# A change to a kernel

A Trainium2 kernel in raw Bass. Each change is traced through the code before it is run; then its result is given, and at the end why.

## The inputs

From the reference program:

~~~python
kernel_name = 'mk_flamingo_gated_d4_seqx_r8_5355d6'
~~~

The reference program's inputs, by name, type and shape:

~~~text
x: float32 [2, 256, 512]
ctx_4096: float32 [2, 512, 512]
g_xattn: float32 [4]
g_ffn: float32 [4]
L0_xattn_Wq: float32 [512, 4096]
L0_xattn_Wk: float32 [512, 512]
L0_xattn_Wv: float32 [512, 512]
L0_xattn_Wo: float32 [4096, 512]
L0_ffn_W_org: float32 [512, 512]
L0_ffn_lora_down: float32 [8, 512, 64]
L0_ffn_lora_up: float32 [8, 64, 512]
L0_ffn_lora_keys: float32 [8, 128]
L0_ffn_Wq: float32 [128, 512]
L1_xattn_Wq: float32 [1536, 512]
L1_xattn_Wk: float32 [384, 512]
L1_xattn_Wv: float32 [384, 512]
L1_xattn_Wo: float32 [512, 1536]
L1_ffn_route_w: float32 [8, 512]
L1_ffn_A: float32 [8, 16, 512]
L1_ffn_Bw: float32 [8, 512, 16]
L2_xattn_Wq: float32 [512, 512]
L2_xattn_Wk: float32 [512, 128]
L2_xattn_Wv: float32 [512, 128]
L2_xattn_Wo: float32 [512, 512]
L2_ffn_gate_w: float32 [1376, 512]
L2_ffn_up_w: float32 [1376, 512]
L2_ffn_down_w: float32 [512, 1376]
L2_ffn_gate_a: float32 [16, 512]
L2_ffn_gate_b: float32 [1376, 16]
L2_ffn_up_a: float32 [16, 512]
L2_ffn_up_b: float32 [1376, 16]
L2_ffn_down_a: float32 [16, 1376]
L2_ffn_down_b: float32 [512, 16]
L3_xattn_x1_scale: float32 [1]
L3_xattn_x1_zp: float32 [1]
L3_xattn_x2_scale: float32 [1]
L3_xattn_x2_zp: float32 [1]
L3_ffn_w_gate: float32 [1376, 512]
L3_ffn_w_up: float32 [1376, 512]
L3_ffn_w_down: float32 [512, 1376]
~~~

## The kernel

This version passes the check below. Parts that the changes do not touch are left out, as marked.

~~~python
from contextlib import ExitStack
import concourse.bass as bass
from concourse import mybir
ALU = mybir.AluOpType
ACT = mybir.ActivationFunctionType
AX = mybir.AxisListType
F32 = mybir.dt.float32
F32R = mybir.dt.float32r
BF16 = mybir.dt.bfloat16
U32 = mybir.dt.uint32
P = 128
D = 512
KT = D // P
B = 2
ROWS = 512
RT = ROWS // P
# ... lines 17 to 21 left out
FH = 1376
FT = -(-FH // P)
FPAD = FT * P
QCH = 3 * FT
MXB = 32
NQ = D // MXB
RNE = 1.5 * 2.0 ** 23
# ... lines 29 to 31 left out
class Count:
    def __init__(self, sem):
        self.sem, self.n, self.it, self.per = sem, 0, None, 0
    def enter(self, it, per):
        self.it, self.per, self.base, self.n = it, per, self.n, 0
    def leave(self, trips):
        assert self.n == self.per, (self.sem, self.n, self.per)
        self.n, self.it = self.base + trips * self.per, None
    def at(self, n):
        return n if self.it is None else self.it * self.per + (self.base + n)
    def inc(self, instruction):
        instruction.then_inc(self.sem, 1)
        self.n += 1
        return self.n
    def wait(self, engine, n=None):
        engine.wait_ge(self.sem, self.at(self.n if n is None else n))
class Attention:
    def __init__(self, tag, heads, kv, hd):
        self.tag, self.heads, self.kv, self.hd = tag, heads, kv, hd
        self.g = heads // kv
        self.items = 4 * self.g
        self.scale = float(hd) ** -0.5
        self.pairs = self.items // 2
# ... lines 55 to 61 left out
        self.steps = [(n, inner.get(n), last.get(n)) for n in range(self.items + 3)]
        self.tail = [("O", self.g - 1, r) for r in range(RT)]
        order = [("Q", 0, 0)] + [j for _, *both in self.steps for j in both if j] + self.tail
        self.place = {j: i + 1 for i, j in enumerate(order)}
        self.jobs = len(order)
        self.stream = [("k", 0), ("v", 0), ("q", 0), ("q", 1)]
# ... lines 68 to 73 stand in the diff
AHEAD = 3
def build(nc, t, out):
    with ExitStack() as ctx:
        sems = {}
        def sem(name):
            if name not in sems:
                sems[name] = ctx.enter_context(nc.semaphore(name))
            return sems[name]
# ... lines 82 to 87 stand in the diff
        x = sb("x", [P, RT, D])
        xn = sb("xn", [P, RT, D])
        xT = sb("xT", [P, 2, KT, ROWS], F32R)
# ... lines 91 to 97 left out
        one = sb("one", [P, 1])
        dve_seq = Count(sem("dve_seq"))
# ... lines 100 to 102 left out
        with ExitStack() as grp:
# ... lines 104 to 110 left out
            prob = sb("prob", [P, 3, S], F32, grp)
            pT = sb("pT", [P, 2, 2, VT, ROWS // B], F32R, grp)
            oT = sb("oT", [P, 2, 2, ROWS], F32R, grp)
# ... lines 114 to 119 stand in the diff
            ctxraw = sb("ctxraw", [P, KT, B * CTX], F32, grp)
        with ExitStack() as grp:
            sb("kept", [P, 10, 512], F32, grp)
# ... lines 123 to 144 left out
        with ExitStack() as grp:
# ... lines 146 to 158 left out
            with ExitStack() as g2:
                l2wkv = sb("l2wkv", [P, 2, KT, 2 * P], F32R, g2)
                l2wkv_raw = sb("l2wkv_raw", [P, KT, 2 * P], F32, g2)
# ... lines 162 to 168 stand in the diff
        identb = sb("identb", [P, P], BF16)
        amax = sb("amax", [P, 64])
        minv = sb("minv", [P, 64])
        mscale = sb("mscale", [P, 3, 64], BF16)
        sz = sb("sz", [P, 4])
        inv = sb("inv", [P, 2])
        zc = sb("zc", [P, 4])
        q2b = sb("q2b", [P, 2 * KT, D], BF16)
        q1b = sb("q1b", [P, RT, D], BF16)
# ... lines 178 to 185 stand in the diff
            f2gb = sb("f2gb", [32, 2, 2, P], F32, grp)
            f2a_raw = sb("f2a_raw", [P, KT, 32], F32, grp)
            f2a = sb("f2a", [P, 2, KT, 32], F32R, grp)
# ... lines 189 to 196 left out
        with ExitStack() as grp:
# ... lines 198 to 208 left out
            hqT = sb("hqT", [P, FT, P], BF16, grp)
        block = ctx.enter_context(nc.Block())
        def layer_done(v, counter, value):
            v.wait_ge(counter, value)
            v.sem_inc(sem("layer_done"), 1)
        def add_to_x(r, b, gate, counter):
            nc.vector.scalar_tensor_tensor(x[:, r, :], bank(b), tg[:, gate:gate + 1], x[:, r, :],
                                           ALU.mult, ALU.add).then_inc(counter, 1)
        def ln_dve(v, s):
# ... lines 218 to 221 left out
            for r in range(RT):
                dve_seq.inc(nc.vector.bn_stats(stat[:, r, :], x[:, r, :]))
            dve_seq.wait(v)
            for r in range(RT):
                dve_seq.inc(nc.vector.bn_aggr(mv[:, r, :], stat[:, r, :]))
            dve_seq.wait(v)
            nc.vector.tensor_scalar(vare[:], mv[:, :, 1], 1e-5, None, ALU.add).then_inc(sem("ln_var"), 1)
            v.wait_ge(sem("ln_rstd"), s + 1)
            for r in range(RT):
                nc.vector.tensor_scalar(xn[:, r, :], x[:, r, :], mv[:, r, 0:1], rstd[:, r:r + 1],
                                        ALU.subtract, ALU.mult).then_inc(sem("rows_ready"), 1)
# ... lines 233 to 253 left out
        def turn_dve(v, u):
            for r in range(RT):
                v.wait_ge(sem("xT_hi"), RT * u + r + 1)
                nc.vector.tensor_tensor(xT[:, LO, :, r * P:(r + 1) * P],
# ... lines 258 to 263 stand in the diff
                    "rden": 2 * A.g, "turned": A.items, "pT_hi": A.items, "pT": A.items,
                    "pv": A.pairs, "oT_hi": A.pairs, "oT": A.pairs, "w_full": A.jobs, "q_hi": A.g,
                    "w": A.jobs}
        credit = {"kv": "vector", "w": "vector", "kv_full": "tensor", "w_full": "tensor", "split": "gpsimd"}
        def at(it, A, name, n):
            before = A0.kv * att_per(A0)["raw" if name.startswith("raw") else name] if A is A1 else 0
            return it * att_per(A)[name] + (before + n + (name in credit))
        def credits(engine, name, A):
            for n, by in credit.items():
                if by == name and A is A0:
                    engine.sem_inc(sem(f"att_{n}"), 1)
        def att_total(A):
            return at(A.kv - 1, A, "w", A.jobs)
        def over_heads(engine, A, stream, between=None):
            stream(0, range(AHEAD))
            if between:
                between()
            with engine.Fori(0, A.kv - 1) as it:
                stream(it, range(AHEAD, len(A.stream)))
                stream(it + 1, range(AHEAD))
# ... lines 284 to 292 stand in the diff
                        sp.wait_ge(s["split"], at(it, A, "split", 0))
                    if w in "kv":
                        sp.dma_start(raw[:, j % 2, 0:KT * A.hd], t[f"{A.tag}_w{w}"][it]).then_inc(s[f"raw{j % 2}"], 16)
                    elif w == "q":
                        sp.dma_start(raw[:, j % 2, 0:KT * A.hd],
                                     t[f"{A.tag}_wq"][it * A.g + h]).then_inc(s[f"raw{j % 2}"], 16)
# ... lines 299 to 308 stand in the diff
                    if w in "kv":
                        dst, src = wkv[:, j, :, 0:KT * A.hd], raw[:, j % 2, 0:KT * A.hd]
                        g.wait_ge(s["kv_full"], at(it, A, "kv_full", 0))
# ... lines 312 to 317 left out
                    g.wait_ge(s[f"raw{j % 2}"], at(it, A, "raw", 16 * (j // 2 + 1)))
                    nc.gpsimd.tensor_tensor(dst[:, HI], src, one[0:src.shape[0], :].to_broadcast(src.shape),
                                            ALU.mult).then_inc(s["split_hi"], 1)
# ... lines 321 to 326 stand in the diff
            hd = A.hd
            credits(pe, "tensor", A)
            def project(w, it, c, b):
# ... lines 330 to 336 left out
            def keys(it, c):
                if c == 0:
                    pe.wait_ge(s["split"], at(it, A, "split", 1))
                    pe.wait_ge(s["kv"], at(it, A, "kv", 0))
                project(0, it, c, c)
            def work(it, job, b=7):
                kind, h, r = job
                if b == 7:
                    pe.wait_ge(s["w"], at(it, A, "w", A.place[job] - 1))
                if kind == "Q":
# ... lines 347 to 360 left out
            def values(it):
                pe.wait_ge(s["split"], at(it, A, "split", 2))
                for c in range(3):
                    pe.wait_ge(s["kv"], at(it, A, "kv", c + 1))
# ... lines 365 to 372 left out
            def head(it, ahead):
                def wait(name, n):
                    pe.wait_ge(s[name], at(it, A, name, n))
                for n, inner, job in A.steps:
                    if n < A.items:
# ... lines 378 to 392 left out
                    if 2 <= n < A.items + 2:
                        m = n - 2
                        wait("exps", m + 1)
                        if m == 0:
                            wait("kv", 6)
# ... lines 398 to 403 left out
                    if 4 <= n < A.items + 3 and n % 2 == 0:
# ... lines 405 to 418 left out
                    if ahead and n >= A.items:
                        keys(it + 1, n - A.items)
                for job in A.tail:
                    work(it, job, TAIL_BANKS[job[2]])
                if ahead:
                    values(it + 1)
            if A is A0:
# ... lines 426 to 437 left out
            with pe.Fori(0, A.kv - 1) as it:
                head(it, True)
            head(A.kv - 1, False)
# ... lines 441 to 452 left out
        def att_act(a, A):
# ... lines 454 to 470 left out
            def head(it, ahead):
                def wait(name, n):
                    a.wait_ge(s[name], at(it, A, name, n))
                for n, inner, job in A.steps:
                    if 2 <= n < A.items + 2:
# ... lines 476 to 481 left out
                    if n < A.items:
# ... lines 483 to 488 left out
                    if 4 <= n < A.items + 3 and n % 2 == 0:
# ... lines 490 to 496 left out
                    if ahead and n >= A.items:
                        keys_or_values(it + 1, n - A.items, n - A.items + 1)
                if ahead:
# ... lines 500 to 503 left out
            with a.Fori(0, A.kv - 1) as it:
                head(it, True)
            head(A.kv - 1, False)
        def turned_p(m, part):
            return pT[:, (m // 2) % 2, part, :, (m % 2) * P:(m % 2 + 1) * P].rearrange("p (a j) c -> p a j c", a=2)
        def att_dve(v, A, gate):
            s = {n: sem(f"att_{n}") for n in att_per(A)}
            hd = A.hd
            def keys_or_values(it, c, his):
# ... lines 513 to 515 left out
                nc.vector.tensor_tensor(to, src, hi.bitcast(F32), ALU.subtract).then_inc(s["kv"], 1)
            def work(it, job, b=7):
                kind, h, r = job
                if kind == "O":
# ... lines 520 to 522 left out
                    nc.vector.scalar_tensor_tensor(x[:, r, :], bank(b), rden[:, RT * h + r:RT * h + r + 1], x[:, r, :],
                                                   ALU.mult, ALU.add).then_inc(s["w"], 1)
                    return
                v.wait_ge(s["q_hi"], at(it, A, "q_hi", h + 1))
                nc.vector.scalar_tensor_tensor(qT[0:hd, h % 2, LO, :], bank(7, 512, hd), A.scale,
                                               qT[0:hd, h % 2, HI, :].bitcast(F32), ALU.mult,
                                               ALU.subtract).then_inc(s["w"], 1)
            def values(it):
# ... lines 531 to 536 stand in the diff
                for n, inner, job in A.steps:
                    if n < A.items:
                        wait("scores", n + 1)
                        sc = ps[:, 2 * (n % 2):2 * (n % 2) + 2, :].rearrange("p a c -> p (a c)")
                        nc.vector.tensor_reduce(nmax[:, n:n + 1], sc[:, 0:S], AX.X, ALU.max,
# ... lines 542 to 544 left out
                    if n % RT == 0 and RT <= n <= A.items:
# ... lines 546 to 549 left out
                        nc.vector.tensor_scalar(rden[:, n - RT:n], rden[:, n - RT:n], tg[:, gate:gate + 1], None,
                                                ALU.mult).then_inc(s["rden"], 1)
                    if 2 <= n < A.items + 2:
# ... lines 553 to 555 left out
                        nc.vector.tensor_tensor(to, ps[:, 4:6, 0:S // 2].rearrange("p a (j c) -> p a j c", j=3),
                                                hi, ALU.subtract).then_inc(s["pT"], 1)
                    if 4 <= n < A.items + 3 and n % 2 == 0:
                        q = (n - 4) // 2
                        h, b = divmod(q, B)
                        wait("oT_hi", q + 1)
                        nc.vector.tensor_tensor(oT[0:hd, h % 2, LO, b * 256:(b + 1) * 256], bank(6, 256, hd),
                                                oT[0:hd, h % 2, HI, b * 256:(b + 1) * 256].bitcast(F32),
# ... lines 564 to 570 stand in the diff
                if ahead:
                    values(it + 1)
            for c in range(3):
                keys_or_values(0, c, c + 1)
            values(0)
            with v.Fori(0, A.kv - 1) as it:
                head(it, True)
            head(A.kv - 1, False)
# ... lines 579 to 641 left out
        def mlp0_dve(v):
            v.wait_ge(sem("xT_hi"), RT * 2)
            nc.vector.tensor_reduce(msum[:], xTf[:].rearrange("p k (b n) -> p k b n", b=B), AX.X,
                                    ALU.add).then_inc(sem("f0_msum"), 1)
            v.wait_ge(sem("f0_small"), 2)
            nc.vector.tensor_reduce(soft[:, 8:9], bank(1, 8, B), AX.X, ALU.max,
                                    negate=True).then_inc(sem("f0_nmax"), 1)
            v.wait_ge(sem("f0_exp"), 1)
            dve_seq.inc(nc.vector.reciprocal(soft[:, 10:11], soft[:, 9:10]))
            dve_seq.wait(v)
            nc.vector.tensor_scalar(coef[:], soft[:, 0:8], soft[:, 10:11], None, ALU.mult).then_inc(sem("f0_coef"), 1)
# ... lines 653 to 658 left out
            for k in range(KT):
                v.wait_ge(sem("f0_h"), k + 1)
                for b in range(B):
                    nc.vector.tensor_scalar(hT[:, k, b * 256:(b + 1) * 256], ps[:, k, b * 256:(b + 1) * 256],
                                            spread[:, k, b:b + 1], None, ALU.mult).then_inc(sem("f0_hT"), 1)
# ... lines 664 to 691 left out
        def mlp1_dve(v):
            for e in range(8):
                last = nc.vector.memset(order8[:, e:e + 1], float(8 - e))
            dve_seq.inc(last)
            logits = ps[:, 4:8, P:P + 8]
            v.wait_ge(sem("f1_h"), 1)
            dve_seq.inc(nc.vector.tensor_reduce(top[:], logits, AX.X, ALU.max))
            dve_seq.wait(v)
            dve_seq.inc(nc.vector.tensor_tensor(hit[:], logits, top[:].to_broadcast([P, RT, 8]), ALU.is_equal))
            dve_seq.wait(v)
            dve_seq.inc(nc.vector.tensor_tensor(hit[:], hit[:], order8[:].unsqueeze(1).to_broadcast([P, RT, 8]),
                                                ALU.mult))
            dve_seq.wait(v)
            dve_seq.inc(nc.vector.tensor_reduce(best[:], hit[:], AX.X, ALU.max))
            dve_seq.wait(v)
            dve_seq.inc(nc.vector.tensor_tensor(hit[:], hit[:], best[:].to_broadcast([P, RT, 8]), ALU.is_equal))
            dve_seq.wait(v)
            dve_seq.inc(nc.vector.tensor_tensor(hit[:], hit[:], top[:].to_broadcast([P, RT, 8]), ALU.mult))
            dve_seq.wait(v)
            for r in range(RT):
                nc.vector.tensor_tensor(wh[:, r, :].rearrange("p (e n) -> p e n", e=8),
                                        ps[:, 4 + r, 0:P].rearrange("p (e n) -> p e n", e=8),
                                        hit[:, r, :].unsqueeze(2).to_broadcast([P, 8, 16]),
                                        ALU.mult).then_inc(sem("f1_wh"), 1)
# ... lines 716 to 743 left out
        def att2_weights_pool(g):
            for n, (to, src) in enumerate(((l2wkv, l2wkv_raw), (l2wq, l2wq_raw))):
                g.wait_ge(sem("l2_w_hi"), n + 1)
                nc.gpsimd.tensor_tensor(to[:, LO], src[:], to[:, HI].bitcast(F32),
                                        ALU.subtract).then_inc(sem("l2_w_lo"), 1)
# ... lines 749 to 972 left out
        def att2_kv_dve(v):
            for c in range(4):
                v.wait_ge(sem("l2_kv_hi"), c + 1)
                nc.vector.tensor_tensor(rounded(krow[:, 2 * c:2 * c + 2, :, 2 * L2D:3 * L2D]), kv_part(c, 0),
                                        krow[:, 2 * c:2 * c + 2, :, 0:L2D], ALU.subtract).then_inc(sem("l2_kv"), 1)
        def att2_dve(v):
            for r in range(RT):
                v.wait_ge(sem("l2_qrow_hi"), 2 * (r + 1))
                nc.vector.scalar_tensor_tensor(rounded(q_slots(r, 1).rearrange("p c a n -> p (c a) n")),
# ... lines 982 to 984 left out
                                               ALU.mult, ALU.subtract).then_inc(sem("l2_qrow"), 1)
            def shift(n):
# ... lines 987 to 990 left out
                nc.vector.tensor_reduce(qrow[:, r, 2 * g + p, at_:at_ + 1], bank(n % 2), AX.X, ALU.max,
                                        negate=True).then_inc(sem("l2_nmax"), 1)
            def rows(g):
# ... lines 994 to 997 left out
                nc.vector.tensor_tensor(
                    xn[:, :, g * 64:(g + 1) * 64].rearrange("p r (c n) -> p r c n", c=4),
                    bank(6).rearrange("p (r c n) -> p r c n", r=RT, c=4)[:, :, :, 0:L2D],
                    rden2[:].rearrange("p (r c) -> p r c", r=RT).unsqueeze(3).to_broadcast([P, RT, 4, L2D]),
                    ALU.mult).then_inc(sem("l2_rows"), 1)
# ... lines 1003 to 1014 left out
            v.sem_inc(sem("rows_ready"), RT)
        def att2_out_dve(v):
            for r in range(RT):
# ... lines 1018 to 1028 stand in the diff
                dve_seq.inc(ins)
                dve_seq.wait(v)
            step(nc.vector.tensor_reduce(amax[:, 0:nb], blocks(src), AX.X, ALU.max, apply_absolute_value=True))
            step(nc.vector.tensor_scalar(amax[:, 0:nb], amax[:, 0:nb], 2.0 ** -100, None, ALU.max))
            dve_seq.inc(nc.vector.tensor_scalar(minv[:, 0:nb].bitcast(U32), amax[:, 0:nb].bitcast(U32), EXP, EXP,
                                                ALU.bitwise_and, ALU.bitwise_xor))
            step(nc.vector.tensor_scalar(amax[:, 0:nb].bitcast(U32), amax[:, 0:nb].bitcast(U32), EXP, None,
                                         ALU.bitwise_and))
            dve_seq.inc(nc.vector.tensor_scalar(mscale[:, slot, 0:nb], amax[:, 0:nb], 0.25, None, ALU.mult))
            step(nc.vector.scalar_tensor_tensor(blocks(y), blocks(src), 2.0, per_block(minv[:, 0:nb]), ALU.mult,
                                                ALU.mult))
            step(nc.vector.tensor_scalar(a.bitcast(U32), y.bitcast(U32), EXP, None, ALU.bitwise_and))
            return nc.vector.tensor_scalar(a, a, 1.0, RNE * 2.0 ** -mbits, ALU.max, ALU.mult)
        def mx_round(engine, q, y, a, seq, waits):
            seq.inc(engine.tensor_tensor(y, y, a, ALU.add))
            seq.wait(waits)
            return engine.tensor_tensor(q, y, a, ALU.subtract)
        def mx_finish(v, q, mbits, slot=0):
            top = (2.0 - 2.0 ** -mbits) * 4.0
            dve_seq.inc(nc.vector.tensor_scalar(q, q, top, -top, ALU.min, ALU.max))
# ... lines 1049 to 1055 stand in the diff
                for count, per in counts:
                    count.enter(i, 2 * per)
                body(i * 2 + first if first else i * 2, 0)
                body(i * 2 + (first + 1), 1)
            for count, per in counts:
                count.leave(trips)
            for j in range(first + 2 * trips, FT):
                body(j, j % 2)
        def loop_rest(engine, body, counts=()):
            trips = (FT - 3) // 2
            with engine.Fori(0, trips) as i:
                for count, per in counts:
                    count.enter(i, 2 * per)
                body(i * 2 + 1, 1)
                body(i * 2 + 2, 0)
            for count, per in counts:
                count.leave(trips)
            for j in range(2 * trips + 1, FT):
                body(j, j % 2)
        W_COLS = {"wg": (0, 2 * D), "wd": (2 * D, 3 * D + 16)}
        def mlp2_sp(sp):
            sp.wait_ge(sem("layer_done"), 5)
            sp.dma_start(f2a_raw[:], t["f2_a"].rearrange("(k p) n -> p k n", p=P)).then_inc(sem("f2_a"), 16)
            sp.dma_start(f2db[:], t["f2_db"]).then_inc(sem("f2_db"), 16)
            sp.dma_start(sz[:], t["l3_sz"].partition_broadcast(P)).then_inc(sem("l3_sz"), 16)
# ... lines 1081 to 1089 stand in the diff
            body(0, 0)
            body(1, 1)
            sp.dma_start(ctxn[:], t["ctx"].rearrange("(c p) n -> p c n", p=P)).then_inc(sem("l3_ctx"), 16)
            loop_tiles(sp, body, first=2)
        def slot_loads(j):
            return (j >> 1) * 16 + 16
        def mlp2_pool(g):
            g.wait_ge(sem("layer_done"), 5)
            nc.gpsimd.memset(identb[:], 0.0).then_inc(sem("constb"), 1)
            nc.gpsimd.memset(onesb[:], 1.0).then_inc(sem("constb"), 1)
            g.wait_ge(sem("constb"), 2)
# ... lines 1101 to 1132 stand in the diff
            pe.wait_ge(sem("xT_lo"), 4 * RT)
            for r in range(RT):
                nc.tensor.matmul(bank(r), zeros[:, 0:P], zeros[:], start=True, stop=False)
# ... lines 1136 to 1143 left out
            def gate_up(j, slot):
                pe.wait_ge(sem(f"f2_gb{slot}"), slot_loads(j))
                pe.wait_ge(sem("f2_wg"), j + 1)
                for w in range(2):
                    if not (isinstance(j, int) and j == 0):
# ... lines 1149 to 1155 left out
            def down_tile(j, slot, last_tile=False):
# ... lines 1157 to 1163 left out
                    last = nc.tensor.matmul(bank(6, 512, 16), f2w[:, slot, wp, 3 * D:3 * D + 16],
                                            f2h[:, slot, hp, :], start=False,
                                            stop=(last_tile and (wp, hp) == PAIRS[-1]))
# ... lines 1167 to 1173 stand in the diff
                                                   w3q[:, slot, w, k * P:(k + 1) * P], identb[:])
                    last.then_inc(sem("m3_turned"), 1)
            pe.wait_ge(sem("constb"), 3)
            gate_up(0, 0)
            with pe.Fori(0, FT // 2) as i:
# ... lines 1179 to 1184 left out
            down_tile(FT - 1, 0, last_tile=True)
            turn_weights(FT - 1, 0)
# ... lines 1187 to 1194 left out
        def mlp2_loop_act(a):
            a.wait_ge(sem("f2_aT_full"), 1)
            nc.scalar.activation(f2aT[:], bank(7, 512, 32), ACT.Copy).then_inc(sem("f2_aT"), 1)
            a.sem_inc(sem("m3_wT"), 1)
# ... lines 1199 to 1201 left out
            def split_hi(part, n, slot):
                lo, hi = W_COLS[part]
                a.wait_ge(sem(f"f2_raw{slot}"), slot_loads(n))
                if not (isinstance(n, int) and n < 2):
# ... lines 1206 to 1211 left out
            def body(j, slot):
                more = not (isinstance(j, int) and j + 2 >= FT)
# ... lines 1214 to 1216 left out
                if not (isinstance(j, int) and j == FT - 1):
# ... lines 1218 to 1220 left out
                for w in range(3):
                    a.wait_ge(sem("m3_turned"), j * 3 + (w + 1))
# ... lines 1223 to 1228 left out
                    nc.scalar.activation(dst, src, ACT.Copy).then_inc(sem("m3_wT"), 1)
# ... lines 1230 to 1235 left out
            loop_tiles(a, body, ahead=2)
            a.wait_ge(sem("f2_down"), FT + 2)
            nc.scalar.activation(f2daT[:], bank(6, 512, 16), ACT.Copy).then_inc(sem("f2_daT"), 1)
        def mlp2_split_dve(v):
            v.wait_ge(sem("f2_a_hi"), 1)
            nc.vector.memset(zeros[:].bitcast(F32), 0.0)
            nc.vector.tensor_tensor(f2a[:, LO], f2a_raw[:], f2a[:, HI].bitcast(F32),
                                    ALU.subtract).then_inc(sem("f2_a_split"), 1)
        def consts3_dve(v):
            v.wait_ge(sem("l3_sz"), 16)
            two = sz[:].rearrange("p (a b) -> p a b", b=2)
            dve_seq.inc(nc.vector.reciprocal(inv[:], two[:, :, 0]))
            dve_seq.inc(nc.vector.tensor_scalar(zc[:, 0:2], two[:, :, 1], -1.0, 128.0, ALU.mult, ALU.add))
            dve_seq.inc(nc.vector.tensor_tensor(zc[:, 2:3], sz[:, 0:1], sz[:, 2:3], ALU.mult))
            dve_seq.wait(v)
# ... lines 1251 to 1272 stand in the diff
                                               ALU.mult).then_inc(sem("f2_g"), 1)
                v.wait_ge(sem("f2_g"), j + 1)
                v.wait_ge(sem("f2_up"), j + 1)
                nc.vector.scalar_tensor_tensor(fh[:], fs[:], 0.5, bank(5), ALU.mult,
                                               ALU.mult).then_inc(sem("f2_h"), 1)
# ... lines 1278 to 1298 stand in the diff
                    last = nc.tensor.matmul(bank(4 + b), onesb[:], q2b[:, KT * b + k, :], start=(k == 0),
                                            stop=(k == KT - 1))
                last.then_inc(sem("l3_col"), 1)
# ... lines 1302 to 1307 left out
            for r in range(RT):
# ... lines 1309 to 1311 left out
                for k in range(KT):
                    last = nc.tensor.matmul(bank(out_banks[r]), q1T[:, k, r * P:(r + 1) * P],
                                            q2b[:, KT * (r // 2) + k, :], start=(k == 0), stop=(k == KT - 1))
# ... lines 1315 to 1321 left out
        def att3_dve(v):
            for b in range(B):
                v.wait_ge(sem("l3_col"), b + 1)
                nc.vector.tensor_scalar(colc[:, b, :], bank(4 + b), zc[:, 0:1], None,
                                        ALU.mult).then_inc(sem("l3_colc"), 1)
            v.wait_ge(sem("rows_ready"), RT * 8)
            dve_seq.inc(nc.vector.tensor_scalar(xn[:], xn[:], inv[:, 0:1], sz[:, 1:2], ALU.mult, ALU.add))
            dve_seq.wait(v)
            dve_seq.inc(nc.vector.tensor_scalar(xn[:], xn[:], 0.0, 255.0, ALU.max, ALU.min))
            dve_seq.wait(v)
            nc.vector.tensor_scalar(q1b[:], xn[:], RNE, RNE + 128.0, ALU.add, ALU.subtract).then_inc(sem("l3_q1"), 1)
            v.wait_ge(sem("l3_q1"), 1)
            dve_seq.inc(nc.vector.tensor_reduce(rowc[:], q1b[:], AX.X, ALU.add))
            dve_seq.wait(v)
            dve_seq.inc(nc.vector.tensor_scalar(rowc[:], rowc[:], zc[:, 1:2], zc[:, 3:4], ALU.mult, ALU.add))
            v.wait_ge(sem("l3_colc"), 2)
            for r in range(RT):
                v.wait_ge(sem("l3_out"), r + 1)
                dve_seq.wait(v)
                dve_seq.inc(nc.vector.tensor_tensor(lin[:], bank(out_banks[r]), colc[:, r // 2, :], ALU.add))
                dve_seq.wait(v)
                dve_seq.inc(nc.vector.tensor_scalar(lin[:], lin[:], rowc[:, r:r + 1], zc[:, 2:3], ALU.add, ALU.mult))
                dve_seq.wait(v)
                dve_seq.inc(nc.vector.tensor_tensor(x[:, r, :], lin[:], x[:, r, :], ALU.add))
# ... lines 1346 to 1348 left out
        def mlp3_pe(pe):
# ... lines 1350 to 1366 left out
            pe.wait_ge(sem("m3_wT"), 3 * FT + 1)
            gate_up(0)
            gate_up(1)
            for r in range(RT):
# ... lines 1371 to 1375 left out
                for j in range(FT):
# ... lines 1377 to 1380 left out
                for j in range(FT):
                    last = nc.tensor.matmul(bank(7), hqT[:, j, :], wdT[:, j, :], start=(j == 0), stop=(j == FT - 1))
                last.then_inc(sem("m3_out"), 1)
        def mlp3_act(a):
# ... lines 1385 to 1390 left out
            for r in range(RT):
# ... lines 1392 to 1395 left out
                for b, lo, hi in ((6, 0, 8), (7, 8, FT)):
# ... lines 1397 to 1399 left out
        def mlp3_pool(g):
            rounding = Count(sem("m3_hrounding"))
            for r in range(RT - 1):
# ... lines 1403 to 1405 left out
                mx_round(nc.gpsimd, hq[:, r % 2], mx2_t[:, r % 2], mx2_a[:, r % 2], rounding,
                         g).then_inc(sem("m3_hrounded"), 1)
        def mlp3_dve(v):
            v.wait_ge(sem("b_turned"), RT)
            def quantise_rows(r):
                v.wait_ge(sem("rows_ready"), RT * 9)
                dve_seq.inc(mx_scale(v, xn[:, r, :], 3, mx3_t[:], mx3_a[:], 2))
                dve_seq.wait(v)
                dve_seq.inc(mx_round(nc.vector, q1b[:, r, :], mx3_t[:], mx3_a[:], dve_seq, v))
                dve_seq.wait(v)
                mx_finish(v, q1b[:, r, :], 3, 2).then_inc(sem("m3_xq"), 1)
            def hidden(r):
                v.wait_ge(sem("m3_e"), r + 1)
                nc.vector.scalar_tensor_tensor(me[:], me[:], 1.0, flat(0), ALU.add,
                                               ALU.mult).then_inc(sem("m3_g"), 1)
                v.wait_ge(sem("m3_g"), r + 1)
                v.wait_ge(sem("m3_up"), r + 1)
                nc.vector.scalar_tensor_tensor(mh[:], me[:], 0.5, flat(3), ALU.mult,
                                               ALU.mult).then_inc(sem("m3_h"), 1)
# ... lines 1425 to 1427 left out
                mx_scale(v, mh[:], 3, mx2_t[:, r % 2], mx2_a[:, r % 2], r % 2).then_inc(sem("m3_hscaled"), 1)
            def quantised(r):
                if r < RT - 1:
                    v.wait_ge(sem("m3_hrounded"), r + 1)
                else:
                    v.wait_ge(sem("m3_hscaled"), RT)
                    v.wait_ge(sem("m3_hturned"), r - 1)
                    dve_seq.inc(mx_round(nc.vector, hq[:, r % 2], mx2_t[:, r % 2], mx2_a[:, r % 2], dve_seq, v))
                    dve_seq.wait(v)
                mx_finish(v, hq[:, r % 2], 3, r % 2).then_inc(sem("m3_hq"), 1)
            def add(r):
# ... lines 1439 to 1443 left out
            for r in range(RT):
# ... lines 1445 to 1447 left out
                if r:
                    add(r - 1)
            add(RT - 1)
            layer_done(v, sem("m3_added"), RT)
        @block.sync
        def _(sp):
# ... lines 1454 to 1458 left out
            att_sp(sp, A0)
# ... lines 1460 to 1468 left out
        def _(g):
            nc.gpsimd.memset(ident[:], 0.0).then_inc(sem("const"), 1)
            nc.gpsimd.memset(neghalf[:], -0.5).then_inc(sem("const"), 1)
            nc.gpsimd.memset(one[:], 1.0).then_inc(sem("const"), 1)
# ... lines 1473 to 1478 left out
            att_pool(g, A0, before_output_weights)
# ... lines 1480 to 1493 left out
        def _(pe):
            att_pe(pe, A0, 0)
# ... lines 1496 to 1510 left out
        def _(a):
# ... lines 1512 to 1518 left out
            att_act(a, A0)
# ... lines 1520 to 1537 left out
        def _(v):
            def split_context(b):
                cols = slice(b * CTX, (b + 1) * CTX)
                v.wait_ge(sem("ctx_hi"), b + 1)
                nc.vector.tensor_tensor(ctxT[:, LO, :, cols], ctxraw[:, :, cols], ctxT[:, HI, :, cols].bitcast(F32),
                                        ALU.subtract).then_inc(sem("ctx_split"), 1)
            credits(v, "vector", A0)
# ... lines 1545 to 1550 left out
            att_dve(v, A0, 0)
            layer_done(v, sem("att_w"), att_total(A0))
# ... lines 1553 to 1574 left out
def layouts(i):
    import numpy as np
    def per_head(w, n):
        d = w.shape[1] // n
        return w.reshape(KT, P, n, d).transpose(2, 1, 0, 3).reshape(n, P, KT * d)
    a = {k: np.asarray(v) for k, v in i.items()}
    def pad(w):
        z = np.zeros(w.shape[:-1] + (FPAD,), w.dtype)
        z[..., :FH] = w
        return z
    def tiles(w):
        return pad(w).reshape(KT, P, FT, P).transpose(2, 1, 0, 3).reshape(FT, P, D)
    def rows(w):
        return pad(w).T.reshape(FT, P, w.shape[0])
    gb = np.zeros((FT, 32, 2, P), np.float32)
    gb[:, 0:16, 0] = pad(a["L2_ffn_gate_b"].T).reshape(16, FT, P).transpose(1, 0, 2)
    gb[:, 16:32, 1] = pad(a["L2_ffn_up_b"].T).reshape(16, FT, P).transpose(1, 0, 2)
    gb = gb.reshape(FT, 32, 2 * P)
    f2w = np.concatenate([tiles(a["L2_ffn_gate_w"].T), tiles(a["L2_ffn_up_w"].T), rows(a["L2_ffn_down_w"]),
                          rows(a["L2_ffn_down_a"])], 2)
    m3w = np.concatenate([rows(a["L3_ffn_w_gate"].T), rows(a["L3_ffn_w_up"].T),
                          pad(a["L3_ffn_w_down"]).reshape(KT, P, FT, P).transpose(2, 1, 0, 3).reshape(FT, P, D)], 2)
    r = {
# ... lines 1598 to 1600 left out
        "l0_wq": per_head(a["L0_xattn_Wq"], A0.heads),
        "l0_wk": per_head(a["L0_xattn_Wk"], A0.kv),
        "l0_wv": per_head(a["L0_xattn_Wv"], A0.kv),
        "l0_wo": a["L0_xattn_Wo"].reshape(A0.heads, A0.hd, D),
# ... lines 1605 to 1620 left out
        "m3_w": m3w,
        "l1_wq": per_head(a["L1_xattn_Wq"].T, A1.heads),
        "l1_wk": per_head(a["L1_xattn_Wk"].T, A1.kv),
        "l1_wv": per_head(a["L1_xattn_Wv"].T, A1.kv),
        "l1_wo": a["L1_xattn_Wo"].T.reshape(A1.heads, A1.hd, D),
    }
    return {k: np.ascontiguousarray(v) for k, v in r.items()}
def kernel(**inputs):
# ... lines 1629 to 1633 left out
    for name, a in layouts(inputs).items():
        arrays[f"in_{name}"] = a
        t[name] = nc.dram_tensor(f"in_{name}", a.shape, _mybir.dt.from_np(a.dtype), kind="ExternalInput").ap()
    out = nc.dram_tensor("out_x", (ROWS, D), _mybir.dt.float32, kind="ExternalOutput").ap()
# ... lines 1638 to 1640 left out
~~~

## The check

Each version is built for the chip and then run in the instruction-level simulator with its race detector on. The run must end, and the outputs must be finite and agree with the reference within bounds. A version can fail by a data race, a semaphore race, a deadlock, NaN or inf, wrong values, a read of memory that it has not written, or a refusal by the build. The simulator fills memory that was never written with NaN and refuses most reads of bytes that still belong to an earlier tile.

## Change 1, to the kernel above

~~~diff
--- before.py
+++ after.py
@@ -68,6 +68,18 @@
         for h in range(self.g):
             self.stream += [("q", h + 2)] * (h + 2 < self.g) + [("o", h)]
         self.split = {w: i + 1 for i, w in enumerate(self.stream)}
+        if self.g == 8:
+            self.tiles, self.first_tile = 2, 0
+            self.amax_at, self.scale_at, self.step_at = {0: 0, 3: 1}, {1: 0, 5: 1}, {2: 0, 6: 1}
+            self.round_after, self.load_before, self.store_before = {11: 0, 16: 1}, {4: 0, 10: 1}, {15: 0}
+        else:
+            self.tiles, self.first_tile = 1, 8
+            self.amax_at, self.scale_at, self.step_at = {0: 0}, {1: 0}, {2: 0}
+            self.round_after, self.load_before, self.store_before = {8: 0}, {4: 0}, {}
+    def tile(self, it, u):
+        return it * self.tiles + (self.first_tile + u)
+    def quantises(self, it):
+        return self.tiles == 2 or not (isinstance(it, int) and it == self.kv - 1)
 A0 = Attention("l0", 32, 4, 128)
 A1 = Attention("l1", 16, 4, 96)
 TAIL_BANKS = (7, 3, 4, 5)
@@ -82,6 +94,7 @@
         def sb(name, shape, dt=F32, scope=ctx):
             return scope.enter_context(nc.sbuf_tensor(name, shape, dt))
         ps = ctx.enter_context(nc.psum_tensor("ps", [P, 8, 512], F32))
+        w3s = nc.dram_tensor("w3s", (FT, P, 3 * D), BF16, kind="Internal").ap()
         def bank(b, n=512, p=P):
             return ps[0:p, b, 0:n]
         ident = sb("ident", [P, P])
@@ -114,6 +127,14 @@
             nmax = sb("nmax", [P, 32], F32, grp)
             rsum = sb("rsum", [P, 32], F32, grp)
             rden = sb("rden", [P, 32], F32, grp)
+            w3in = sb("w3in", [P, 3 * D], F32, grp)
+            w3y = sb("w3y", [P, 3 * D], F32, grp)
+            w3a = sb("w3a", [P, 3 * D], F32, grp)
+            w3o = sb("w3o", [P, 3 * D], BF16, grp)
+            w3amax = sb("w3amax", [P, 3 * NQ], F32, grp)
+            w3inv = sb("w3inv", [P, 3 * NQ], F32, grp)
+            w3scale = sb("w3scale", [P, 3 * NQ], BF16, grp)
+            w3turn = sb("w3turn", [P, 1], F32, grp)
             vturn = prob[:].rearrange("p a c -> p (a c)")[:, 0:3 * 512].rearrange("p (c n) -> p c n", c=3)
         with ExitStack() as grp:
             sb("kept0", [P, 10, 512], F32, grp)
@@ -162,7 +183,6 @@
                 l2wq_raw = sb("l2wq_raw", [P, KT, D], F32, g2)
                 l2wq = sb("l2wq", [P, 2, KT, D], F32R, g2)
         early.close()
-        w3raw = sb("w3raw", [P, 2, 3, D])
         w3q = sb("w3q", [P, 2, 3, D], BF16)
         wguT = sb("wguT", [P, 2, KT, FPAD], BF16)
         wdT = sb("wdT", [P, FT, D], BF16)
@@ -178,8 +198,6 @@
         onesb = sb("onesb", [P, P], BF16)
         rowc = sb("rowc", [P, RT])
         with ExitStack() as grp:
-            mx_a = sb("mx_a", [P, 2, 3 * D], F32, grp)
-            mx_t = sb("mx_t", [P, 2, 3 * D], F32, grp)
             ctxn = sb("ctxn", [P, 2 * KT, D], F32, grp)
             f2raw = sb("f2raw", [P, 2, 3 * D + 16], F32, grp)
             f2w = sb("f2w", [P, 2, 2, 3 * D + 16], F32R, grp)
@@ -258,6 +276,11 @@
                                         bank(TURN_BANK.get(u, 0) + r).rearrange("p (k c) -> p k c", k=KT),
                                         xT[:, HI, :, r * P:(r + 1) * P].bitcast(F32),
                                         ALU.subtract).then_inc(sem("xT_lo"), 1)
+        EXP = 0x7F800000
+        def blocks(ap):
+            return ap.rearrange("p (b c) -> p b c", c=MXB)
+        def per_block(ap):
+            return ap.unsqueeze(2).to_broadcast([ap.shape[0], ap.shape[1], MXB])
         def att_per(A):
             return {"raw": 16 * (1 + A.g), "split_hi": 2 + 2 * A.g, "split": 2 + 2 * A.g, "kv_full": 9,
                     "kv_hi": 9, "kv": 6, "scores": A.items, "nmax": A.items, "exps": A.items,
@@ -284,9 +307,21 @@
             stream(A.kv - 1, range(AHEAD, len(A.stream)))
         def att_sp(sp, A):
             s = {n: sem(f"att_{n}") for n in ("raw0", "raw1", "split")}
+            def load_weights(it, u):
+                n = A.tile(it, u)
+                sp.wait_ge(sem("w3_scaled"), n + 1)
+                sp.dma_start(w3in[:], t["m3_w"][n]).then_inc(sem("w3_raw"), 16)
+            def store_weights(it, u):
+                sp.wait_ge(sem("w3_done"), A.tile(it, u) * 5 + 10)
+                sp.sem_inc(sem("w3_turn"), 1)
+                sp.dma_start(w3s[A.tile(it, u)], w3o[:]).then_inc(sem("w3_stored"), 16)
             def load(it, entries):
                 for j in entries:
                     w, h = A.stream[j]
+                    if j in A.load_before and A.quantises(it):
+                        load_weights(it, A.load_before[j])
+                    if j in A.store_before:
+                        store_weights(it, A.store_before[j])
                     if j >= 2:
                         sp.wait_ge(s["split"], at(it, A, "split", j - 1))
                     else:
@@ -299,10 +334,32 @@
                     else:
                         sp.dma_start(raw[0:A.hd, j % 2, :],
                                      t[f"{A.tag}_wo"][it * A.g + h]).then_inc(s[f"raw{j % 2}"], 16)
+                    if j == AHEAD - 1 and not (isinstance(it, int) and it == 0):
+                        store_weights(it - 1, A.tiles - 1)
+            if A is A0:
+                sp.sem_inc(sem("w3_stored"), 16)
             over_heads(sp, A, load)
+            if A is A0:
+                store_weights(A.kv - 1, A.tiles - 1)
         def att_pool(g, A, layer_norm):
             s = {n: sem(f"att_{n}") for n in ("raw0", "raw1", "split_hi", "split", "kv_full", "w_full")}
             credits(g, "gpsimd", A)
+            def round_weights(it, u):
+                n = A.tile(it, u)
+                g.wait_ge(sem("w3_step"), n * 2 + 2)
+                nc.gpsimd.tensor_tensor(w3turn[:], one[:], one[:], ALU.mult)
+                nc.gpsimd.tensor_scalar(w3a[:], w3a[:], 1.0, RNE * 0.5, ALU.max, ALU.mult).then_inc(sem("w3_done"), 1)
+                nc.gpsimd.tensor_scalar(w3y[:], w3y[:], 6.0, -6.0, ALU.min, ALU.max).then_inc(sem("w3_done"), 1)
+                g.wait_ge(sem("w3_done"), n * 5 + 7)
+                nc.gpsimd.tensor_tensor(w3y[:], w3y[:], w3a[:], ALU.add).then_inc(sem("w3_done"), 1)
+                g.wait_ge(sem("w3_done"), n * 5 + 8)
+                g.wait_ge(sem("w3_stored"), n * 16 + 16)
+                nc.gpsimd.tensor_tensor(w3o[:], w3y[:], w3a[:], ALU.subtract).then_inc(sem("w3_done"), 1)
+                g.wait_ge(sem("w3_done"), n * 5 + 9)
+                nc.gpsimd.tensor_tensor(blocks(w3o[:]), blocks(w3o[:]), per_block(w3scale[:]),
+                                        ALU.mult).then_inc(sem("w3_done"), 1)
+            if A is A0:
+                g.sem_inc(sem("w3_done"), 5)
             def split(it, entries):
                 for j in entries:
                     w, h = A.stream[j]
@@ -321,6 +378,8 @@
                     g.wait_ge(s["split_hi"], at(it, A, "split_hi", j + 1))
                     nc.gpsimd.tensor_tensor(dst[:, LO], src, dst[:, HI].bitcast(F32),
                                             ALU.subtract).then_inc(s["split"], 1)
+                    if j in A.round_after and A.quantises(it):
+                        round_weights(it, A.round_after[j])
             over_heads(g, A, split, layer_norm)
         def att_pe(pe, A, u):
             s = {n: sem(f"att_{n}") for n in att_per(A)}
@@ -531,6 +590,29 @@
                 work(it, ("Q", 0, 0))
                 for c in range(3):
                     keys_or_values(it, 3 + c, 6 + c + 1)
+            def block_maxima(n):
+                v.wait_ge(sem("w3_raw"), n * 16 + 16)
+                nc.vector.tensor_reduce(w3amax[:], blocks(w3in[:]), AX.X, ALU.max,
+                                        apply_absolute_value=True).then_inc(sem("w3_small"), 1)
+                v.wait_ge(sem("w3_small"), n * 4 + 1)
+                nc.vector.tensor_scalar(w3amax[:], w3amax[:], 2.0 ** -100, None, ALU.max).then_inc(sem("w3_small"), 1)
+                v.wait_ge(sem("w3_small"), n * 4 + 2)
+                nc.vector.tensor_scalar(w3inv[:].bitcast(U32), w3amax[:].bitcast(U32), EXP, EXP,
+                                        ALU.bitwise_and, ALU.bitwise_xor).then_inc(sem("w3_small"), 1)
+                nc.vector.tensor_scalar(w3amax[:].bitcast(U32), w3amax[:].bitcast(U32), EXP, None,
+                                        ALU.bitwise_and).then_inc(sem("w3_small"), 1)
+            def scale_weights(n):
+                v.wait_ge(sem("w3_small"), n * 4 + 4)
+                v.wait_ge(sem("w3_done"), n * 5 + 5)
+                nc.vector.scalar_tensor_tensor(blocks(w3y[:]), blocks(w3in[:]), 2.0, per_block(w3inv[:]), ALU.mult,
+                                               ALU.mult).then_inc(sem("w3_scaled"), 1)
+            def step_of_weights(n):
+                nc.vector.tensor_scalar(w3scale[:], w3amax[:], 0.25, None, ALU.mult).then_inc(sem("w3_step"), 1)
+                v.wait_ge(sem("w3_scaled"), n + 2)
+                nc.vector.tensor_scalar(w3a[:].bitcast(U32), w3y[:].bitcast(U32), EXP, None,
+                                        ALU.bitwise_and).then_inc(sem("w3_step"), 1)
+            if A is A0:
+                v.sem_inc(sem("w3_scaled"), 1)
             def head(it, ahead):
                 def wait(name, n):
                     v.wait_ge(s[name], at(it, A, name, n))
@@ -564,7 +646,14 @@
                                                 ALU.subtract).then_inc(s["oT"], 1)
                     if job:
                         work(it, job)
-                    if ahead and n >= A.items:
+                    if n % RT == 1 and A.quantises(it):
+                        if n // RT in A.amax_at:
+                            block_maxima(A.tile(it, A.amax_at[n // RT]))
+                        if n // RT in A.scale_at:
+                            scale_weights(A.tile(it, A.scale_at[n // RT]))
+                        if n // RT in A.step_at:
+                            step_of_weights(A.tile(it, A.step_at[n // RT]))
+                    if ahead and A.items <= n < A.items + 3:
                         keys_or_values(it + 1, n - A.items, n - A.items + 1)
                 for job in A.tail:
                     work(it, job, TAIL_BANKS[job[2]])
@@ -1018,11 +1107,6 @@
                 v.wait_ge(sem("l2_out"), r + 1)
                 add_to_x(r, 4 + r, 4, sem("added"))
             layer_done(v, sem("added"), 3 * RT)
-        EXP = 0x7F800000
-        def blocks(ap):
-            return ap.rearrange("p (b c) -> p b c", c=MXB)
-        def per_block(ap):
-            return ap.unsqueeze(2).to_broadcast([ap.shape[0], ap.shape[1], MXB])
         def mx_scale(v, src, mbits, y, a, slot=0):
             nb = src.shape[1] // MXB
             def step(ins):
@@ -1049,7 +1133,6 @@
             dve_seq.wait(v)
             return nc.vector.tensor_tensor(blocks(q), blocks(q), per_block(mscale[:, slot, 0:q.shape[1] // MXB]),
                                            ALU.mult)
-        MXN = 8
         def loop_tiles(engine, body, counts=(), ahead=1, first=0):
             trips = (FT - first - ahead) // 2
             with engine.Fori(0, trips) as i:
@@ -1081,9 +1164,12 @@
             def body(j, slot):
                 sp.wait_ge(sem("f2_wd"), j + 1)
                 sp.dma_start(f2raw[:, slot], t["f2_w"][j]).then_inc(sem(f"f2_raw{slot}"), 16)
-                sp.wait_ge(sem("m3_q"), j + 1)
-                sp.dma_start(w3raw[:, slot], t["m3_w"][j].rearrange("p (w n) -> p w n", w=3)).then_inc(
-                    sem(f"m3_raw{slot}"), 16)
+                if isinstance(j, int) and j == 0:
+                    sp.wait_ge(sem("w3_stored"), 16 * FT + 16)
+                if not (isinstance(j, int) and j < 2):
+                    sp.wait_ge(sem("m3_turned"), j * 3 - 3)
+                sp.dma_start(w3q[:, slot], w3s[j].rearrange("p (w n) -> p w n", w=3)).then_inc(
+                    sem(f"m3_q{slot}"), 16)
                 sp.wait_ge(sem("f2_down"), j + 1)
                 sp.dma_start(f2gb[:, slot], t["f2_gb"][j].rearrange("p (w n) -> p w n", w=2)).then_inc(
                     sem(f"f2_gb{slot}"), 16)
@@ -1101,32 +1187,35 @@
             nc.gpsimd.affine_select(out=identb[:], in_=identb[:], compare_op=ALU.not_equal, fill=1.0, base=0,
                                     pattern=[[-1, P]], channel_multiplier=1).then_inc(sem("constb"), 1)
             g.sem_inc(sem("f2_wd"), 2)
-            rounding = Count(sem("m3_rounding"))
             def split_lo(part, n, slot):
                 lo, hi = W_COLS[part]
                 g.wait_ge(sem(f"f2_{part}_hi"), n + 1)
                 nc.gpsimd.tensor_tensor(f2w[:, slot, LO, lo:hi], f2raw[:, slot, lo:hi],
                                         f2w[:, slot, HI, lo:hi].bitcast(F32), ALU.subtract).then_inc(
                                             sem(f"f2_{part}"), 1)
-            def round_weights(n, slot):
-                g.wait_ge(sem("m3_scaled"), n + 1)
-                if not (isinstance(n, int) and n < 2):
-                    g.wait_ge(sem("m3_wT"), n * 3 - 2)
-                mx_round(nc.gpsimd, w3q[:, slot].rearrange("p w n -> p (w n)"), mx_t[:, slot], mx_a[:, slot],
-                         rounding, g).then_inc(sem("m3_rounded"), 1)
+            def quantise_context(b):
+                half = slice(KT * b, KT * b + KT)
+                counted = sem("l3_ctx_seq")
+                nc.gpsimd.tensor_scalar(ctxn[:, half], ctxn[:, half], inv[:, 1:2], sz[:, 3:4], ALU.mult,
+                                        ALU.add).then_inc(counted, 1)
+                g.wait_ge(counted, 2 * b + 1)
+                nc.gpsimd.tensor_scalar(ctxn[:, half], ctxn[:, half], 0.0, 255.0, ALU.max, ALU.min).then_inc(counted, 1)
+                g.wait_ge(counted, 2 * b + 2)
+                nc.gpsimd.tensor_scalar(q2b[:, half], ctxn[:, half], RNE, RNE + 128.0, ALU.add,
+                                        ALU.subtract).then_inc(sem("l3_qctx"), 1)
             def body(j, slot):
                 if not (isinstance(j, int) and j + 2 >= FT):
                     split_lo("wg", j + 2, slot)
-                if not (isinstance(j, int) and j + 1 >= FT):
-                    round_weights(j + 1, 1 - slot)
-                if not (isinstance(j, int) and j + 2 >= FT):
                     split_lo("wd", j + 2, slot)
             for n in range(2):
                 split_lo("wg", n, n)
                 split_lo("wd", n, n)
-            round_weights(0, 0)
+            g.wait_ge(sem("l3_consts"), 1)
+            g.wait_ge(sem("l3_ctx"), 16)
+            quantise_context(0)
             body(0, 0)
-            loop_rest(g, body, [(rounding, 1)])
+            loop_rest(g, body)
+            quantise_context(1)
         def mlp2_pe(pe):
             pe.sem_inc(sem("f2_down"), 2)
             pe.wait_ge(sem("f2_a_split"), 1)
@@ -1167,7 +1256,7 @@
                 last.then_inc(sem("f2_down"), 1)
             def turn_weights(j, slot):
                 for w in range(3):
-                    pe.wait_ge(sem("m3_q"), j + 3)
+                    pe.wait_ge(sem(f"m3_q{slot}"), slot_loads(j))
                     pe.wait_ge(sem("m3_wT"), j * 3 + (w + 1))
                     for k in range(KT):
                         last = nc.tensor.transpose(bank(7, 256).bitcast(BF16)[:, k * P:(k + 1) * P],
@@ -1251,22 +1340,8 @@
             dve_seq.inc(nc.vector.tensor_tensor(zc[:, 2:3], zc[:, 2:3], tg[:, 6:7], ALU.mult))
             dve_seq.inc(nc.vector.tensor_scalar(zc[:, 3:4], zc[:, 0:1], zc[:, 1:2], float(D), ALU.mult, ALU.mult))
             dve_seq.wait(v)
-        def quantise_context(v):
-            v.wait_ge(sem("l3_ctx"), 16)
-            dve_seq.inc(nc.vector.tensor_scalar(ctxn[:], ctxn[:], inv[:, 1:2], sz[:, 3:4], ALU.mult, ALU.add))
-            dve_seq.wait(v)
-            dve_seq.inc(nc.vector.tensor_scalar(ctxn[:], ctxn[:], 0.0, 255.0, ALU.max, ALU.min))
-            dve_seq.wait(v)
-            nc.vector.tensor_scalar(q2b[:], ctxn[:], RNE, RNE + 128.0, ALU.add, ALU.subtract).then_inc(
-                sem("l3_qctx"), 1)
+            v.sem_inc(sem("l3_consts"), 1)
         def mlp2_dve(v):
-            v.sem_inc(sem("m3_q"), 2)
-            def scale_weights(n, slot):
-                v.wait_ge(sem(f"m3_raw{slot}"), slot_loads(n))
-                if not (isinstance(n, int) and n < 2):
-                    v.wait_ge(sem("m3_rounded"), n - 1)
-                mx_scale(v, w3raw[:, slot].rearrange("p w n -> p (w n)"), 1, mx_t[:, slot], mx_a[:, slot],
-                         slot).then_inc(sem("m3_scaled"), 1)
             def body(j, slot):
                 v.wait_ge(sem("f2_e"), j + 1)
                 nc.vector.scalar_tensor_tensor(fs[:], fe[:], 1.0, bank(4), ALU.add,
@@ -1278,21 +1353,15 @@
                 v.wait_ge(sem("f2_hi"), j + 1)
                 nc.vector.tensor_tensor(f2h[:, slot, LO], fh[:], f2h[:, slot, HI].bitcast(F32),
                                         ALU.subtract).then_inc(sem("f2_lo"), 1)
-                if not (isinstance(j, int) and j + 1 >= FT):
-                    scale_weights(j + 1, 1 - slot)
-                v.wait_ge(sem("m3_rounded"), j + 1)
-                mx_finish(v, w3q[:, slot].rearrange("p w n -> p (w n)"), 1, slot).then_inc(sem("m3_q"), 1)
-            scale_weights(0, 0)
             body(0, 0)
-            quantise_context(v)
-            loop_rest(v, body, [(dve_seq, MXN)])
+            loop_rest(v, body)
             for r in range(RT):
                 v.wait_ge(sem("f2_out"), r + 1)
                 add_to_x(r, r, 5, sem("added"))
             layer_done(v, sem("added"), 4 * RT)
         out_banks = (6, 7, 4, 5)
         def att3_pe(pe):
-            pe.wait_ge(sem("l3_qctx"), 1)
+            pe.wait_ge(sem("l3_qctx"), 2)
             pe.wait_ge(sem("layer_done"), 6)
             for b in range(B):
                 for k in range(KT):
~~~

### Trace

1. Hunks in order.
 - Attention: schedule tables and `tile`/`quantises`.
 - DRAM: `w3s`.
 - Attention group: `w3in`, `w3y`, `w3a`, `w3o`, `w3amax`, `w3inv`, `w3scale`, `w3turn`.
 - `w3raw`, `mx_a`, `mx_t` go; `EXP`/`blocks`/`per_block` move up.
 - SP: `load_weights`, `store_weights`, credit of 16 on `w3_stored`.
 - Pool: `round_weights`, credit of 5 on `w3_done`.
 - DVE: `block_maxima`, `scale_weights`, `step_of_weights`, credit of 1 on `w3_scaled`.
 - mlp2: SP loads `w3q` from `w3s` on `m3_q0`/`m3_q1`; Pool takes `quantise_context` in two halves; PE waits `m3_q{slot}`; DVE loses the weight work and `MXN`; `att3_pe` waits `l3_qctx` 2.

2. Tile coverage. FT = ceil(1376/128) = 11. A0 has g = 8, kv = 4, `tile = it*2 + u`, giving 0..7. A1 gives 8 + it, and `quantises` excludes the literal it = 3, so 8, 9, 10. Loads total 11. Stores: A0 u = 0 before j = 15 (0, 2, 4, 6); u = 1 after j = 2 of the next `it` (1, 3, 5), and 7 after `over_heads`. A1 stores 8, 9, 10 at j = 2 of it+1. The final 192 in `16 * FT + 16` equals 16 credit + 176.

3. Does the load overwrite `w3in` too soon? Load n waits `w3_scaled >= n+1`. With credit 1, that is the scale of tile n-1 complete; n = 0 is met by the credit, n = 7 by 8. The maxima of n-1 finished before that scale via `w3_small`. Each load is alone in flight on `w3_raw`, so `n*16+16` is exact.

4. DVE chain. Reduce, wait 4n+1, floor, wait 4n+2, inverse and mask, wait 4n+4 before the scale: four increments a tile. `w3inv` reads `w3amax` just before the masking rewrites it on the same engine. `w3a` is made after `w3_scaled >= n+2`, the scale of n itself. All read-after-writes carry a wait, as the Trainium skill's VectorE page demands.

5. Pool chain. `w3_done` gets five a tile: 5n+6 (`w3a`), +7 (`w3y` clamp), +8 (add), +9 (subtract), +10 (scale). The waits 5n+7, 5n+8, 5n+9 each cover their producers. The unsignalled `w3turn` write precedes signalled ones on that queue, and nobody reads it. `w3y`, `w3a`, `w3scale` of n+1 are written by DVE after `w3_done >= 5(n+1)+5 = 5n+10`, the last Pool read of n. `w3o` is overwritten after `w3_stored >= 16n+16`, the store of n-1. The store itself waits 5n+10. For n = 0 the only increment available to the wait of 16 is the credit, since store 0 needs that rounding.

6. The skill's DMA page says a DMA semaphore should be dedicated and 0 at its first DMA use. `w3_stored` is at 16 when store 0 is issued. Every threshold includes that 16 and stores are serial, so the counts stay exact; whether a tool refuses the credit is not shown. This remains a small risk.

7. Values. y lies in (-8, 8). Clamping to ±6 now comes before rounding. In [4, 8) the step is 2: y = 7 formerly became 8 then 6, now 6 then 6. y = 5 goes to 4 both ways. `w3a` comes from y before the clamp, with exponent 4 either way. `RNE * 0.5` is the old `RNE * 2.0 ** -mbits`. Multiplying by a power of two in bf16 is exact. Zero padding rows give 0 times a finite inverse. No change in values.

8. Deadlock in A0? Stream indexes: 4 q2, 5 o0, ..., 11 o3, 15 o5, 16 o6, 17 o7. DVE n = 1 needs tile 2it, issued before j = 4, after load 3, which needs only split 1. DVE n = 13 needs tile 2it+1, issued before j = 10 after the scale at n = 5. DVE n = 21 waits for Pool's rounding after j = 11, which needs the step at n = 9 and o3's slot; the slot line is left out, yet O1 should be finished well before step 21. Rounding after 16 needs DVE n = 25, and o7 is needed only for the tail. Store before 15 follows load 14, which implies split 12, past the rounding. Store after j = 2 follows load 2, which implies split 0 of the next head, past rounding 16. No cycle appears.

9. A1: items 16. Maxima n = 1, scale n = 5, step n = 9, rounding after j = 8. Tile 8 waits `w3_done >= 45`, which is tile 7. The bound `A.items <= n < A.items + 3` repeats the old range, steps ending at items + 2.

10. mlp2 loads. `w3q` slot reuse for j waits `m3_turned >= 3j-3`: j = 2 waits 3, tile 0 turned; j = 10 waits 27, tiles 0..8. PE waits `slot_loads(j)`: j = 10 gives 96, six loads into slot 0. `w3s` reads follow the wait for 192 on the same SP sequencer. SP's `f2_gb` load of j now follows the turn of j-2; the PE loop is left out, but the printed ends suggest down then turn per tile, before the gate of j+2.

11. Removed waits. The Pool waits on `m3_scaled` and `m3_wT` protected only the rounding removed here. `f2w` slots remain guarded through `f2_{part}_hi`. Pool `body` splits wg and wd up to j+2 = 10 at j = 8, skipped at 9 and 10. `dve_seq` is no longer used in the DVE loop, so dropping the count of 8 leaves it consistent.

12. Context. Half 0 uses `l3_ctx_seq` 1, 2; half 1 uses 3, 4. `inv`, `sz` are ready by `l3_consts`, incremented after `dve_seq.wait(v)`. The ctx DMA follows SP bodies 0 and 1, whose `f2_wd` and `f2_down` waits are met by credits of 2, so Pool blocking before its body 0 closes no loop. `ctxn` now lies at the base later used by the last group; `colc` and `lin` are written after `l3_col`/`l3_out`, hence after `l3_qctx >= 2`.

13. Overlays and space. The attention group grows by 6+6+6+3 KiB plus about 0.6 KiB. `ctxraw` starts after the 20 KiB of `kept0` and takes about 16 KiB; `prob`, `pT`, `oT` push `w3in` beyond it. Could mlp0 or layer-2 buffers lie over `w3o` while store 7 or 10 reads it, or over `w3in` when tile 8 is prefetched? The sizes (lines 104 to 110, 123 to 158) are left out; the new tiles stand last in the group, the highest addresses. Neither fault nor total can be established.

14. Weighing. No printed line fails. The riskiest new access is Pool's overwrite of `w3o` against the DRAM store, closed by `g.wait_ge(sem("w3_stored"), n * 16 + 16)`. The remaining doubt is an overlay race or SBUF space in unseen lines. The forecast is a pass.

Verdict before the run: it passes the check (chance of passing: 71 in 100).

### Result

The version passed the check. It also gave the right result on a Trainium2 chip.

## Why change 1 passed

A near version deadlocked:

~~~text
DeadlockException: Deadlock detected!
simulate(): machine quiescent with 9 timeline(s) still parked — deadlock:
  Core 0: PL waits for SP, SP waits for PL.
  The program has branches, so an instruction said to be still to come may never run.
  Core 0: PL is stuck at I-702 (TensorTensor, kernel.py:355): w3_stored (Sem108) is 16 and must be >= 32. SP I-257 (DMACopy, kernel.py:317) would add 16, but comes 25 instructions after I-11546, where SP is stuck.
[cut]
~~~

From that version to this one:

~~~diff
--- before.py
+++ after.py
@@ -313,7 +313,7 @@
                 sp.dma_start(w3in[:], t["m3_w"][n]).then_inc(sem("w3_raw"), 16)
             def store_weights(it, u):
-                n = A.tile(it, u)
-                sp.wait_ge(sem("w3_done"), n * 5 + 10)
-                sp.dma_start(w3s[n], w3o[:]).then_inc(sem("w3_stored"), 16)
+                sp.wait_ge(sem("w3_done"), A.tile(it, u) * 5 + 10)
+                sp.sem_inc(sem("w3_turn"), 1)
+                sp.dma_start(w3s[A.tile(it, u)], w3o[:]).then_inc(sem("w3_stored"), 16)
             def load(it, entries):
                 for j in entries:
@@ -321,5 +321,5 @@
                     if j in A.load_before and A.quantises(it):
                         load_weights(it, A.load_before[j])
-                    if False:
+                    if j in A.store_before:
                         store_weights(it, A.store_before[j])
                     if j >= 2:
@@ -335,4 +335,6 @@
                         sp.dma_start(raw[0:A.hd, j % 2, :],
                                      t[f"{A.tag}_wo"][it * A.g + h]).then_inc(s[f"raw{j % 2}"], 16)
+                    if j == AHEAD - 1 and not (isinstance(it, int) and it == 0):
+                        store_weights(it - 1, A.tiles - 1)
             if A is A0:
                 sp.sem_inc(sem("w3_stored"), 16)
~~~

The place most open to failure is the single buffer `w3o`. Pool may rewrite it only after `g.wait_ge(sem("w3_stored"), n * 16 + 16)`, so each store must be issued before SP itself has to wait on Pool's later work.

The first wait (16) is met by the credit. Tile 1, rounded after j = 16, needs 32. `if j in A.store_before` issues store 0 before load 15; that store waits `w3_done` 10, and load 14 already implies split 12, past the rounding after j = 11. Tile 2 needs 48, supplied by the store after j = 2 of the next head.

The near version had `if False:` and lacked the `AHEAD - 1` store. Only the store after `over_heads` remained in A0. The message fits: Pool's TensorTensor sees `w3_stored` at 16, the credit alone, and needs 32, so n = 1. SP's DMACopy that would add 16 comes 25 instructions after the point where SP is stuck. What SP waits for at that point, I-11546, is not printed; likely it is a `split` wait that Pool can no longer meet.

The deciding rule comes from the code, and the message confirms it. The added `w3_turn` increment has no printed wait. The chip run is also reported right.

The trace in hindsight. Steps 5 and 8 decided it: the 16n+16 wait, then store 0 before load 15 and store 1 after j = 2, each behind the split it needs.

Step 13: "about 0.6 KiB" is false as summed from the shapes: 192 + 192 + 96 + 4 = 484 bytes, about 0.47 KiB.

Step 6's doubt is settled for this case: the checker accepted the credit of 16 and the chip result was right, though the skill's DMA page says the semaphore must be 0 at first DMA use.

Steps 8 (weight slot), 10 (PE loop), 12 (addresses of `colc` and `lin`) and 13 (overlays, `ctxraw` size) leaned on left-out lines. The pass shows the build found space and the check reported no overlay race.

To carry over. When a single staging buffer is refilled behind a store-completion wait, check for each tile that its predecessor's store is issued before the storing queue reaches a wait that only the refilling engine's later work, behind that refill, can meet.
